# Row-minimum reduction of the masked attention scores on the Vector engine: its starting value, and a small write ahead of it

A Trainium2 kernel in raw Bass, reviewed for correctness before it was run.

## The reference

~~~python
import numpy as np
import jax
import jax.numpy as jnp
def _softmax(x, axis=-1):
    return jax.nn.softmax(x, axis=axis)
def _gelu(x):
    return jax.nn.gelu(x, approximate=True)
def _silu(x):
    return jax.nn.silu(x)
def _sigmoid(x):
    return jax.nn.sigmoid(x)
def _layernorm(x, axis=-1, eps=1e-05):
    m = jnp.mean(x, axis=axis, keepdims=True)
    v = jnp.var(x, axis=axis, keepdims=True)
    return (x - m) / jnp.sqrt(v + eps)
def _scatter_add(tgt, idx, src, axis=0):
    return tgt.at[idx].add(src)
def _segment_sum(src, seg, n):
    return jax.ops.segment_sum(src, seg, n)
kernel_name = 'mk_adj_preln_d2_adj_r2_726514'
def setup_inputs(seed: int=0):
    np.random.seed(seed)
    _w = jnp.asarray
    def _rec_inputs():
        import jax
        import jax.numpy as jnp
        _gk = jax.random.key(seed)
        x = 7.22e-05 + 1 * jax.random.normal(jax.random.fold_in(_gk, 1), (128, 128, 256), jnp.float32)
        _w = (1.0 + jnp.arange(128, dtype=jnp.float32)) ** (-0.5)
        _w = _w / _w.mean()
        _pij = jnp.clip(0.03125 * _w[:, None] * _w[None, :], 0.0, 1.0)
        _a = jax.random.uniform(jax.random.fold_in(_gk, 2), (128, 128, 128)) < _pij
        adj = _a.astype(jnp.int32)
        return (x, adj)
    x, adj = _rec_inputs()
    def _L0_gnn_setup():
        import jax, jax.numpy as jnp
        import numpy as np
        ALPHA = 0.2
        NEG_INF = -1000000000.0
        key = jax.random.key(seed)
        k1, k2, k3, k4 = jax.random.split(key, 4)
        B, N, IN, OUT = (8, 1024, 256, 32)
        graph_input = jax.random.normal(k1, (B, N, IN), dtype=jnp.float32)
        adj = jax.random.randint(k2, (B, N, N), 0, 2, dtype=jnp.int32)
        W_fc = jax.random.normal(k3, (OUT, IN), dtype=jnp.float32) * (1.0 / np.sqrt(IN))
        W_attn = jax.random.normal(k4, (1, 2 * OUT), dtype=jnp.float32) * (1.0 / np.sqrt(2 * OUT))
        return {'graph_input': graph_input, 'adj': adj, 'W_fc': W_fc, 'W_attn': W_attn}
    _L0_gnn_all = _L0_gnn_setup()
    _L0_gnn_in = {k: v for k, v in _L0_gnn_all.items() if k in ('W_fc', 'W_attn')}
    del _L0_gnn_all
    def _L1_gnn_setup():
        import jax, jax.numpy as jnp
        import numpy as np
        L = 3
        D = 256
        B, N = (8, 512)
        EPS = 1e-05
        def layernorm(x, gamma, beta):
            mu = jnp.mean(x, axis=-1, keepdims=True)
            var = jnp.var(x, axis=-1, keepdims=True)
            return (x - mu) * jax.lax.rsqrt(var + EPS) * gamma + beta
        key = jax.random.key(seed)
        ks = jax.random.split(key, 12)
        s = 1.0 / np.sqrt(D)
        node_features = jax.random.normal(ks[0], (B, N, D), dtype=jnp.float32)
        adjacency_matrix = jax.random.randint(ks[1], (B, N, N), 0, 2, dtype=jnp.int32)
        return {'node_features': node_features, 'adjacency_matrix': adjacency_matrix, 'attn_w': jax.random.normal(ks[2], (L, 2 * D), dtype=jnp.float32) * (1.0 / np.sqrt(2 * D)), 'attn_b': jax.random.normal(ks[3], (L,), dtype=jnp.float32) * 0.01, 'W1': jax.random.normal(ks[4], (L, D, 4 * D), dtype=jnp.float32) * s, 'b1': jnp.zeros((L, 4 * D), dtype=jnp.float32), 'W2': jax.random.normal(ks[5], (L, 4 * D, D), dtype=jnp.float32) * (1.0 / np.sqrt(4 * D)), 'b2': jnp.zeros((L, D), dtype=jnp.float32), 'g1': jnp.ones((L, D), dtype=jnp.float32), 'beta1': jnp.zeros((L, D), dtype=jnp.float32), 'g2': jnp.ones((L, D), dtype=jnp.float32), 'beta2': jnp.zeros((L, D), dtype=jnp.float32)}
    _L1_gnn_all = _L1_gnn_setup()
    _L1_gnn_in = {k: v for k, v in _L1_gnn_all.items() if k in ('attn_w', 'attn_b', 'W1', 'b1', 'W2', 'b2', 'g1', 'beta1', 'g2', 'beta2')}
    del _L1_gnn_all
    return {'x': x, 'adj': adj, 'L0_gnn_W_fc': _L0_gnn_in['W_fc'], 'L0_gnn_W_attn': _L0_gnn_in['W_attn'], 'L1_gnn_attn_w': _L1_gnn_in['attn_w'], 'L1_gnn_attn_b': _L1_gnn_in['attn_b'], 'L1_gnn_W1': _L1_gnn_in['W1'], 'L1_gnn_b1': _L1_gnn_in['b1'], 'L1_gnn_W2': _L1_gnn_in['W2'], 'L1_gnn_b2': _L1_gnn_in['b2'], 'L1_gnn_g1': _L1_gnn_in['g1'], 'L1_gnn_beta1': _L1_gnn_in['beta1'], 'L1_gnn_g2': _L1_gnn_in['g2'], 'L1_gnn_beta2': _L1_gnn_in['beta2']}
def reference(x, adj, L0_gnn_W_fc, L0_gnn_W_attn, L1_gnn_attn_w, L1_gnn_attn_b, L1_gnn_W1, L1_gnn_b1, L1_gnn_W2, L1_gnn_b2, L1_gnn_g1, L1_gnn_beta1, L1_gnn_g2, L1_gnn_beta2):
    import jax
    import jax.numpy as jnp
    def _L0_gnn_ref(graph_input, adj, W_fc, W_attn):
        import jax, jax.numpy as jnp
        import numpy as np
        ALPHA = 0.2
        NEG_INF = -1000000000.0
        h = jnp.einsum('bni,oi->bno', graph_input, W_fc)
        out_dim = W_fc.shape[0]
        a1 = W_attn[0, :out_dim]
        a2 = W_attn[0, out_dim:]
        f1 = jnp.einsum('bno,o->bn', h, a1)
        f2 = jnp.einsum('bno,o->bn', h, a2)
        scores = jax.nn.leaky_relu(f1[:, :, None] + f2[:, None, :], negative_slope=ALPHA)
        scores = jnp.where(adj == 0, NEG_INF, scores)
        attn = jax.nn.softmax(scores, axis=2)
        h_prime = jnp.einsum('bnm,bmi->bni', attn, graph_input)
        return jax.nn.elu(h_prime)
    def _L1_gnn_ref(node_features, adjacency_matrix, attn_w, attn_b, W1, b1, W2, b2, g1, beta1, g2, beta2):
        import jax, jax.numpy as jnp
        import numpy as np
        L = 3
        D = 256
        B, N = (8, 512)
        EPS = 1e-05
        def layernorm(x, gamma, beta):
            mu = jnp.mean(x, axis=-1, keepdims=True)
            var = jnp.var(x, axis=-1, keepdims=True)
            return (x - mu) * jax.lax.rsqrt(var + EPS) * gamma + beta
        n = adjacency_matrix.shape[-1]
        mask = adjacency_matrix.astype(jnp.float32) + jnp.eye(n, dtype=jnp.float32) > 0
        x = node_features
        d = x.shape[-1]
        for l in range(attn_w.shape[0]):
            si = x @ attn_w[l, :d]
            sj = x @ attn_w[l, d:]
            scores = si[:, :, None] + sj[:, None, :] + attn_b[l]
            scores = jnp.where(scores >= 0, scores, 0.2 * scores)
            scores = jnp.where(mask, scores, -jnp.inf)
            attn = jax.nn.softmax(scores, axis=-1)
            agg = jnp.einsum('bij,bjd->bid', attn, x)
            h = layernorm(x + agg, g1[l], beta1[l])
            ff = jax.nn.gelu(h @ W1[l] + b1[l], approximate=False) @ W2[l] + b2[l]
            x = layernorm(h + ff, g2[l], beta2[l])
        return x
    h = jnp.maximum(_layernorm(x, axis=-1), 0.0)
    x = x + _L0_gnn_ref(h, adj, L0_gnn_W_fc, L0_gnn_W_attn)
    h = jnp.maximum(_layernorm(x, axis=-1), 0.0)
    x = x + _L1_gnn_ref(h, adj, L1_gnn_attn_w, L1_gnn_attn_b, L1_gnn_W1, L1_gnn_b1, L1_gnn_W2, L1_gnn_b2, L1_gnn_g1, L1_gnn_beta1, L1_gnn_g2, L1_gnn_beta2)
    return x
_drawn_inputs = setup_inputs
def setup_inputs(seed=0):
    import zlib
    import numpy as np
    out = dict(_drawn_inputs(seed))
    spreads = {'L1_gnn_b1': (0.0, 0.1),
     'L1_gnn_b2': (0.0, 0.1),
     'L1_gnn_g1': (1.0, 0.2),
     'L1_gnn_beta1': (0.0, 0.1),
     'L1_gnn_g2': (1.0, 0.2),
     'L1_gnn_beta2': (0.0, 0.1)}
    factors = {'L1_gnn_attn_b': 64.0}
    for name, (base, spread) in spreads.items():
        noise = np.random.default_rng([zlib.crc32(name.encode()), seed]).standard_normal(out[name].shape)
        drawn = base * np.exp(spread * noise) if base else spread * noise
        out[name] = jnp.asarray(drawn.astype(out[name].dtype))
    for name, factor in factors.items():
        out[name] = (out[name] * factor).astype(out[name].dtype)
    return out
~~~

## The kernel before

This version passed the check below.

Parts that the change does not touch are left out, as marked.

~~~python
from contextlib import ExitStack
import concourse.bass as bass
from concourse import mybir
ALU = mybir.AluOpType
ACT = mybir.ActivationFunctionType
AX = mybir.AxisListType.X
F32 = mybir.dt.float32
F32R = mybir.dt.float32r
BF16 = mybir.dt.bfloat16
I32 = mybir.dt.int32
P = 128
T = 4
EPS = 1e-5
SLOPE = 0.2
RISE = (1.0 - SLOPE) / SLOPE
BIG = 2.0 ** 100
class Step:
    def __init__(self, s, off=0, off0=0):
        self.s, self.off, self.off0 = s, off, off0
    def nth(self, unit, per=1, j=None):
        return unit * per + (per if j is None else j) + self.off * per
    def nth0(self, group, per=1, j=None):
        return group * per + (per if j is None else j) + self.off0 * per
def build(nc, x, adj, w_fc, w_attn0, attn_w, attn_b, w1, b1, w2, b2, g1, beta1, g2, beta2, out):
    B, N, D = x.shape
    L = w1.shape[0]
    F = w1.shape[2]
    O = w_fc.shape[0]
    K1 = D // P
    C = F // P
    G = B // T
    CH = 8
    PER = L * CH
    FILL = 6
    LATE = 4
    U = L * G
    assert N == P and K1 == 2 and C == 8 and L == 3 and G % CH == 0
    def layer(n):
        return n % PER // CH
    def group(n):
        return n // PER * CH + n % CH
    x_u = x.rearrange("(g t) n d -> g n t d", t=T)
    adj_u = adj.rearrange("(g t) n m -> g n t m", t=T)
    out_u = out.rearrange("(g t) n d -> g n t d", t=T)
    xs_u = nc.dram_tensor("x_scratch", (L * G, P, T, D), F32, kind="Internal").ap()
    r_u = nc.dram_tensor("r_scratch", (G, P, T, D), F32, kind="Internal").ap()
    m_u = nc.dram_tensor("m_scratch", (G, P, T, P // 2), I32, kind="Internal").ap()
    ctx = ExitStack()
    with ctx:
        def sb(name, shape, dt=F32):
            return ctx.enter_context(nc.sbuf_tensor(name, shape, dt))
        def sem(name):
            return ctx.enter_context(nc.semaphore(name))
        w1_hi = sb("w1_hi", [P, L, K1, F], F32R)
        w1_lo = sb("w1_lo", [P, L, K1, F], F32R)
        w2_hi = sb("w2_hi", [P, L, C, D], F32R)
        w2_lo = sb("w2_lo", [P, L, C, D], F32R)
        b1_eff = sb("b1_eff", [P, L, C])
        g1_row = sb("g1_row", [P, L, D])
        bb_row = sb("bb_row", [P, L, D])
        g2_row = sb("g2_row", [P, L, D])
        beta2_row = sb("beta2_row", [P, L, D])
        aw_row = sb("aw_row", [P, L, 2 * D])
        ab_col = sb("ab_col", [P, L])
        g1_col = sb("g1_col", [P, L, K1])
        beta1_col = sb("beta1_col", [P, L, K1])
        b1_col = sb("b1_col", [P, L, C])
        a_col = sb("a_col", [O, 2])
        v_row = sb("v_row", [P, 2, D])
        ident = sb("ident", [P, P])
        ident_b = sb("ident_b", [P, P], BF16)
        eye_i = sb("eye_i", [P, P], I32)
        neg_half = sb("neg_half", [P, T])
        spare = sb("spare", [P, 2 + T])
        xb = [sb(f"xb{i}", [P, T, D]) for i in range(2)]
        hb = [sb(f"hb{i}", [P, T, D]) for i in range(2)]
        HC = C // 2
        with ExitStack() as stage:
            raw1 = [[stage.enter_context(nc.sbuf_tensor(f"raw1_{l}{k}", [P, F], F32)) for k in range(K1)]
                    for l in range(L)]
            raw2 = [[stage.enter_context(nc.sbuf_tensor(f"raw2_{l}{k}", [P, HC, D], F32)) for k in range(K1)]
                    for l in range(1)]
        g_hi = sb("g_hi", [P, C, T * P], F32R)
        g_lo = sb("g_lo", [P, C, T * P], F32R)
        zt_hi = sb("zt_hi", [P, K1, T * P], F32R)
        zt_lo = sb("zt_lo", [P, K1, T * P], F32R)
        e1 = sb("e1", [P, T, P])
        et = sb("et", [P, T, P])
        wfc = et[0:O, :, :].rearrange("p t m -> p (t m)")[:, 0:D]
        ub = sb("ub", [P, T, D])
        vb = sb("vb", [P, T, D])
        xo = sb("xo", [P, T, D])
        adj_i = sb("adj_i", [P, T, P], I32)
        m1 = [sb(f"m1_{i}", [P, T, P], BF16) for i in range(2)]
        m_new = sb("m_new", [P, T, P], BF16)
        dots = [sb(f"dots_{i}", [P, 2, T]) for i in range(2)]
        si = sb("si", [P, T])
        low = sb("low", [P, T])
        rsum = sb("rsum", [P, T])
        rinv = sb("rinv", [P, T])
        st1 = sb("st1", [P, T, 6])
        mv1 = sb("mv1", [P, T, 2])
        ve1 = sb("ve1", [P, T])
        rs1 = sb("rs1", [P, T])
        st2 = sb("st2", [P, T, 6])
        mv2 = sb("mv2", [P, T, 2])
        ve2 = sb("ve2", [P, T])
        rs2 = sb("rs2", [P, T])
        nm2 = sb("nm2", [P, T])
        nm1 = sb("nm1", [P, T])
        xin = [sb(f"xin{i}", [P, T, D]) for i in range(2)]
        h0 = [sb(f"h0_{i}", [P, T, D]) for i in range(2)]
        elu_r = sb("elu_r", [P, T, D])
        et0 = sb("et0", [P, T, P])
        e0 = sb("e0", [P, T, P])
        m0 = sb("m0", [P, T, P], BF16)
        dots0 = sb("dots0", [P, 2, T])
        si0 = sb("si0", [P, T])
        low0 = sb("low0", [P, T])
        rsum0 = sb("rsum0", [P, T])
        rinv0 = [sb(f"rinv0_{i}", [P, T]) for i in range(2)]
        st3 = sb("st3", [P, T, 6])
        mv3 = sb("mv3", [P, T, 2])
        ve3 = sb("ve3", [P, T])
        rs3 = sb("rs3", [P, T])
        nm3 = sb("nm3", [P, T])
        st4 = sb("st4", [P, T, 6])
        mv4 = sb("mv4", [P, T, 2])
        ve4 = sb("ve4", [P, T])
        rs4 = sb("rs4", [P, T])
        nm4 = sb("nm4", [P, T])
        late_rows = xin[1].rearrange("p t d -> p (t d)")
        bank = [ctx.enter_context(nc.psum_tensor(f"bank{i}", [P, 512], F32)) for i in range(4)]
        ps_y = bank[2:4]
        turn = [0, 2, 3, 1, 2, 0, 3, 1]
        fill_a, fill_z = (bank[0], bank[2]), (bank[3], bank[1])
        ps_s = ctx.enter_context(nc.psum_tensor("ps_s", [P, T * P], F32))
        ps_s0 = ctx.enter_context(nc.psum_tensor("ps_s0", [P, T * P], F32))
        ps_u = [ctx.enter_context(nc.psum_tensor(f"ps_u{i}", [P, 512], F32)) for i in range(2)]
        attn_in = sem("attn_in")
        const_in = sem("const_in")
        aw_in = sem("aw_in")
        rows_in = sem("rows_in")
        w_in = [sem(f"w_in{l}") for l in range(L)]
        late_in = sem("late_in")
        zeroed = sem("zeroed")
        ident_ready = sem("ident_ready")
        b1_ps = sem("b1_ps")
        v_ps = sem("v_ps")
        pro = sem("pro")
        w_hi_ready = sem("w_hi_ready")
        w1_ready = sem("w1_ready")
        w2_ready = sem("w2_ready")
        b1_ready = sem("b1_ready")
        adj_in = sem("adj_in")
        x_in = sem("x_in")
        y_out = sem("y_out")
        r_in = sem("r_in")
        m_in = sem("m_in")
        m_out = sem("m_out")
        h_out = sem("h_out")
        xin_in = sem("xin_in")
        x_odd_in = sem("x_odd_in")
        xr_in = sem("xr_in")
        r_out = sem("r_out")
        masks_sum = sem("masks_sum")
        masks_ready = sem("masks_ready")
        dots_ready = sem("dots_ready")
        scores_ready = sem("scores_ready")
        si_ready = sem("si_ready")
        above_ready = sem("above_ready")
        low_ready = sem("low_ready")
        e_ready = sem("e_ready")
        rinv_ready = sem("rinv_ready")
        et_ps = sem("et_ps")
        et_ready = sem("et_ready")
        agg_done = sem("agg_done")
        u_done = sem("u_done")
        st1_ready = sem("st1_ready")
        mv1_ready = sem("mv1_ready")
        ve1_ready = sem("ve1_ready")
# ... lines 182 to 269 left out
        def steps(eng, body, between):
# ... lines 271 to 279 left out
            for s in range(U - PER, U + 2):
                body(Step(s))
        def by_graph(eng, dst, src, other, op):
            for t in range(T):
                ins = eng.tensor_tensor(dst[:, t, :], src[:, t, :], other(t), op)
            return ins
        def affine(eng, st, u):
            l = layer(u)
# ... lines 288 to 290 left out
            eng.wait_ge(xo_scaled, st.nth(u))
            by_graph(eng, xo, xo, lambda t: beta2_row[:, l, :], ALU.add).then_inc(xo_shifted if last else xo_ready, 1)
        def residual(eng, st, u):
            if layer(u) == L - 1:
                eng.wait_ge(xo_shifted, st.nth0(group(u)))
                eng.wait_ge(r_in, 16 * st.nth0(group(u)))
                by_graph(eng, xo, xo, lambda t: xin[1][:, t, :], ALU.add).then_inc(xo_ready, 1)
        block = ctx.enter_context(nc.Block())
        @block.sync
# ... lines 300 to 564 left out
        def _(act):
# ... lines 566 to 584 left out
            def exps(e, scores, lows, sums):
                for t in range(T):
                    a = act.activation(e[:, t, :], scores[:, t * P:(t + 1) * P], ACT.Exp, bias=lows[:, t:t + 1],
                                       scale=-1.0, accum_out=sums[:, t:t + 1])
                return a
            def normed(dst, src, rs, nm, function):
                for t in range(T):
                    a = act.activation(dst[:, t, :], src[:, t, :], function, bias=nm[:, t:t + 1], scale=rs[:, t:t + 1])
                return a
            def body(st):
                s = st.s
                v0, v1, v2, v3 = early(s), middle(s), late(s), end(s)
                def turned0():
                    if v2 is not None:
                        act.wait_ge(et0_ps, st.nth0(v2))
                        if v2:
                            act.wait_ge(agg0_done, st.nth0(v2 - 1, T))
                        act.activation(et0.rearrange("p t m -> p (t m)"), ps_s0[:, :], ACT.Copy).then_inc(et0_ready, 1)
                def high_rows():
                    if live(s + 1):
                        act.wait_ge(zt_ps, st.nth(s + 1))
                        for k in range(K1):
                            src = fill_z[k] if s < 0 else ps_u[k]
                            act.activation(zt_hi[:, k, :], src[:, :], ACT.Copy).then_inc(zt_hi_ready, 1)
                def next_above():
                    if live(s + 2):
                        act.wait_ge(scores_ready, st.nth(s + 2))
                        act.wait_ge(si_ready, st.nth(s + 2))
                        above(e1, ps_s, si).then_inc(above_ready, 1)
                def first_above():
                    if v1 is not None:
                        act.wait_ge(scores0_ready, st.nth0(v1))
                        act.wait_ge(si0_ready, st.nth0(v1))
                        above(e0, ps_s0, si0).then_inc(above0_ready, 1)
                def next_exps():
                    if live(s + 2):
                        act.wait_ge(low_ready, st.nth(s + 2))
                        exps(e1, ps_s, low, rsum).then_inc(e_ready, 1)
                def first_exps():
                    if v1 is not None:
                        act.wait_ge(low0_ready, st.nth0(v1))
                        if v1:
                            act.wait_ge(et0_ps, st.nth0(v1 - 1))
                        exps(e0, ps_s0, low0, rsum0).then_inc(e0_ready, 1)
                def first_rows():
                    if v0 is not None:
                        act.wait_ge(nm4_ready, st.nth0(v0))
                        if v0 >= 2:
                            act.wait_ge(agg0_done, st.nth0(v0 - 2, T))
                        if v0 >= CH + 2:
                            act.wait_ge(h_out, 16 * st.nth0(v0 - 2 - CH))
                        normed(h0[v0 % 2], x_rows(v0), rs4, nm4, ACT.Relu).then_inc(h0_ready, 1)
                def second_norm():
                    if live(s - 1):
                        act.wait_ge(nm2_ready, st.nth(s - 1))
                        if live(s - 2):
                            act.wait_ge(y_out, 16 * st.nth(s - 2))
                        normed(xo, vb, rs2, nm2, ACT.Identity).then_inc(z2_ready, 1)
                def first_norm():
                    if early_norm(s):
                        act.wait_ge(nm1_ready, st.nth(s + 1))
                        normed(ub, ub, rs1, nm1, ACT.Identity).then_inc(z_ready, 1)
                def make_rows():
                    if v3 is not None:
                        act.wait_ge(nm3_ready, st.nth0(v3))
                        if v3 < CH and live(s + 1):
                            act.wait_ge(u_done, st.nth(s + 1))
                        normed(made(v3), elu_r, rs3, nm3, ACT.Relu).then_inc(x_made, 1)
                def elus():
                    if v2 is not None:
                        act.wait_ge(rinv0_ready, st.nth0(v2))
                        if v2:
                            act.wait_ge(r_out, 16 * st.nth0(v2 - 1))
                            act.wait_ge(x_made, st.nth0(v2 - 1))
                        for t in range(T):
                            if t % 2 == 0:
                                act.wait_ge(agg0_done, st.nth0(v2, T, t + 2))
                            src = ps_u[t // 2][:, t % 2 * D:(t % 2 + 1) * D]
                            act.activation(elu_r[:, t, :], src, ACT.Relu, scale=rinv0[v2 % 2][:, t:t + 1])
                            a = act.activation(src, src, ACT.Exp, scale=rinv0[v2 % 2][:, t:t + 1])
                            if t % 2 == 1:
                                a.then_inc(elu_parts, 1)
                def turned():
                    if live(s + 2):
                        act.wait_ge(et_ps, st.nth(s + 2))
                        if live(s + 1):
                            act.wait_ge(agg_done, st.nth(s + 1, T))
                        act.activation(et.rearrange("p t m -> p (t m)"), ps_s[:, :], ACT.Copy).then_inc(et_ready, 1)
                first_chunk = v3 is not None and v3 < CH
                if s < 0:
                    turned0()
                    next_above()
                    first_above()
                    first_norm()
                    next_exps()
                    first_exps()
                    high_rows()
                    first_rows()
                    make_rows()
                    elus()
                    turned()
                    if s == -4:
                        high_halves(0)
                    return
                if live(s):
                    for c in range(C):
                        act.wait_ge(ff1_done, st.nth(s, C, c + 1))
                        block_in = bank[turn[c]][:, :]
                        bias = b1_eff[:, layer(s), c:c + 1]
                        act.activation(g_hi[:, c, :], block_in, ACT.Gelu, bias=bias).then_inc(g_hi_ready, 1)
                        act.wait_ge(g_hi_ready, st.nth(s, C, c + 1))
                        act.activation(block_in, block_in, ACT.Gelu, bias=bias).then_inc(gelu_done, 1)
                        if c == 0:
                            next_above()
                        if c == 1:
                            turned0()
                else:
                    turned0()
                high_rows()
                first_above()
                if first_chunk:
                    make_rows()
                next_exps()
                first_exps()
                first_rows()
                if late_piece(s) is not None:
                    late_half(*late_piece(s))
                if first_chunk:
                    elus()
                    turned()
                    second_norm()
                    return
                second_norm()
                make_rows()
                elus()
                turned()
            steps(act, body, {})
        @block.vector
        def _(dve):
            done = [0]
            def link(ins):
                done[0] += 1
                ins.then_inc(pro, 1)
                dve.wait_ge(pro, done[0])
            link(dve.memset(neg_half[:, :], -0.5))
            dve.wait_ge(v_ps, 1)
            link(dve.tensor_copy(v_row.rearrange("p a d -> p (a d)"), ps_s[:, :]))
            def low_halves(l):
                for k in range(K1):
                    dve.wait_ge(w_hi_ready, 2 * (K1 * l + k) + 1)
                    dve.scalar_tensor_tensor(out=w1_lo[:, l, k, :], in0=raw1[l][k][:, :],
                                             scalar=g1_col[:, l, k:k + 1], in1=w1_hi[:, l, k, :].bitcast(F32),
                                             op0=ALU.mult, op1=ALU.subtract).then_inc(w1_ready, 1)
            def late_low_half(l, k, second):
                if not second:
                    dve.wait_ge(w_hi_ready, 2 * K1 * l + k + 1)
                    dve.scalar_tensor_tensor(out=w1_lo[:, l, k, :], in0=late_rows,
                                             scalar=g1_col[:, l, k:k + 1], in1=w1_hi[:, l, k, :].bitcast(F32),
                                             op0=ALU.mult, op1=ALU.subtract).then_inc(w1_ready, 1)
            def rows():
                dve.wait_ge(b1_ps, L)
                dve.tensor_tensor(b1_eff.rearrange("p l c -> p (l c)"), bank[3][:, 0:L * C],
                                  b1_col.rearrange("p l c -> p (l c)"), ALU.add).then_inc(b1_ready, 1)
                dve.wait_ge(rows_in, 16 * 5)
                link(dve.tensor_tensor(bb_row[:, :, :], bb_row[:, :, :], xo[:, 0:L, :], ALU.add))
                link(dve.tensor_scalar(beta2_row[:, L - 1, :], beta2_row[:, L - 1, :], -1.0, None, ALU.add))
            def row_lows(nth, u, e, scores, lows, above_done, ready):
                dve.wait_ge(above_done, nth(u))
                for t in range(T):
                    src = scores[:, t * P:(t + 1) * P]
                    ins = dve.tensor_tensor_reduce(src, src, e[:, t, :], -SLOPE, BIG, ALU.add, ALU.min,
                                                   lows[:, t:t + 1])
                ins.then_inc(ready, 1)
            def inverse_sums(nth, u, sums, inv, e_done, ready):
                dve.wait_ge(e_done, nth(u))
                dve.reciprocal(inv[:, :], sums[:, :]).then_inc(ready, 1)
            def row_dots(nth, u, dot, rows, vec, ready, junk, graphs=range(T)):
                for t in graphs:
                    for j in range(2):
                        if t:
                            dve.wait_ge(ready, nth(u, 2 * T, 2 * t + j - 1))
                        dve.tensor_tensor_reduce(junk[:, j, :], rows[:, t, :], vec(j), 1.0, 0.0,
                                                 ALU.mult, ALU.add, dot[:, j, t:t + 1]).then_inc(ready, 1)
            def statistics(rows, st_t, ready):
                for t in range(T):
                    ins = dve.bn_stats(st_t[:, t, :], rows[:, t, :])
                ins.then_inc(ready, 1)
            def moments(st_t, mv, mv_ready):
                for t in range(T):
                    ins = dve.bn_aggr(mv[:, t, :], st_t[:, t, :])
                ins.then_inc(mv_ready, 1)
            def variance(nth, u, mv, ve, mv_ready, ve_ready):
                dve.wait_ge(mv_ready, nth(u))
                dve.tensor_scalar(ve[:, :], mv[:, :, 1], EPS, None, ALU.add).then_inc(ve_ready, 1)
            def shift(nth, u, mv, rs, nm, rs_ready, nm_ready):
                dve.wait_ge(rs_ready, nth(u))
                dve.scalar_tensor_tensor(out=nm[:, :], in0=mv[:, :, 0], scalar=-1.0, in1=rs[:, :],
                                         op0=ALU.mult, op1=ALU.mult).then_inc(nm_ready, 1)
            def body(st):
                s = st.s
                v0, v1, v2, v3 = early(s), middle(s), late(s), end(s)
                def g_low(c):
                    if live(s):
                        dve.wait_ge(gelu_done, st.nth(s, C, c + 1))
                        dve.tensor_tensor(g_lo[:, c, :], bank[turn[c]][:, :], g_hi[:, c, :].bitcast(F32),
                                          ALU.subtract).then_inc(g_lo_ready, 1)
                def first_lows():
                    if v1 is not None:
                        row_lows(st.nth0, v1, e0, ps_s0, low0, above0_ready, low0_ready)
                junk = ub if s >= 0 else vb
                sums_early = v0 is not None and early_step(v0) < 0
                def mask_sums(v):
                    dve.wait_ge(adj_in, 16 * st.nth0(v))
                    if v:
                        dve.wait_ge(m_out, 16 * st.nth0(v - 1))
                    dve.tensor_tensor(m_new[:, :, :], adj_i[:, :, :],
                                      eye_i[:, :].unsqueeze(1).to_broadcast((P, T, P)), ALU.add).then_inc(masks_sum, 1)
                def next_dots(graphs):
                    if live(s + 3):
                        if graphs[0] == 0:
                            if s < 0:
                                dve.wait_ge(dots0_ready, st.nth0(v0, 2 * T))
                            if s + 3 < CH:
                                dve.wait_ge(x_made, st.nth0(s + 3))
                            else:
                                dve.wait_ge(x_in, 16 * st.nth(s + 3 - CH))
                            if s >= 0 and live(s + 1):
                                dve.wait_ge(h_scaled, st.nth(s + 1))
                                dve.wait_ge(zt_ps, st.nth(s + 1))
                        l3 = layer(s + 3)
                        row_dots(st.nth, s + 3, dots[(s + 3) % 2], xb[(s + 3) % 2],
                                 lambda j: aw_row[:, l3, j * D:(j + 1) * D], dots_ready, junk, graphs)
                def first_dots():
                    if v0 is not None:
                        dve.wait_ge(h0_ready, st.nth0(v0))
                        if live(s + 3) and s >= 0:
                            dve.wait_ge(dots_ready, st.nth(s + 3, 2 * T))
                        row_dots(st.nth0, v0, dots0, h0[v0 % 2], lambda j: v_row[:, j, :], dots0_ready, junk)
                def sum_rows():
                    if live(s + 1):
                        dve.wait_ge(rinv_ready, st.nth(s + 1))
                        if live(s):
                            dve.wait_ge(h_ready, st.nth(s))
                            dve.wait_ge(zt_ps, st.nth(s))
                        if live(s + 2):
                            dve.wait_ge(dots_ready, st.nth(s + 2, 2 * T))
                        if early(s - 1) is not None:
                            dve.wait_ge(dots0_ready, st.nth0(early(s - 1), 2 * T))
                        for t in range(T):
                            if t % 2 == 0:
                                dve.wait_ge(agg_done, st.nth(s + 1, T, t + 2))
                            ins = dve.scalar_tensor_tensor(
                                out=ub[:, t, :], in0=(fill_a if s < 0 else ps_u)[t // 2][:, t % 2 * D:(t % 2 + 1) * D],
                                scalar=rinv[:, t:t + 1], in1=xb[(s + 1) % 2][:, t, :], op0=ALU.mult, op1=ALU.add)
                        ins.then_inc(u_done, 1)
                        dve.wait_ge(u_done, st.nth(s + 1))
                        statistics(ub, st1, st1_ready)
                        dve.wait_ge(st1_ready, st.nth(s + 1))
                def first_variance():
                    if live(s + 1):
                        if not live(s):
                            dve.tensor_copy(spare[:, 2:2 + T], neg_half[:, :])
                        moments(st1, mv1, mv1_ready)
                        variance(st.nth, s + 1, mv1, ve1, mv1_ready, ve1_ready)
                def next_lows():
                    if live(s + 2):
                        row_lows(st.nth, s + 2, e1, ps_s, low, above_ready, low_ready)
                def next_heads():
                    if live(s + 3):
                        dve.wait_ge(dots_ready, st.nth(s + 3, 2 * T))
                        l3 = layer(s + 3)
                        dve.tensor_scalar(si[:, :], dots[(s + 3) % 2][:, 0, :], ab_col[:, l3:l3 + 1], RISE,
                                          ALU.add, ALU.mult).then_inc(si_ready, 1)
                def first_heads():
                    if v0 is not None:
                        dve.wait_ge(dots0_ready, st.nth0(v0, 2 * T))
                        dve.tensor_scalar(si0[:, :], dots0[:, 0, :], RISE, None, ALU.mult).then_inc(si0_ready, 1)
                def first_norm():
                    if early_norm(s):
                        shift(st.nth, s + 1, mv1, rs1, nm1, rs1_ready, nm1_ready)
                    elif live(s + 1):
                        dve.wait_ge(rs1_ready, st.nth(s + 1))
                        for t in range(T):
                            ins = dve.tensor_scalar(ub[:, t, :], ub[:, t, :], mv1[:, t, 0:1], rs1[:, t:t + 1],
                                                    ALU.subtract, ALU.mult)
                        ins.then_inc(z_ready, 1)
                def input_statistics():
                    if v0 is not None:
                        if v0 in (1, 3):
                            dve.wait_ge(x_odd_in, 16 * (v0 + 1) // 2)
                        else:
                            dve.wait_ge(xin_in, 16 * st.nth0(v0))
                        statistics(x_rows(v0), st4, st4_ready)
                        dve.wait_ge(st4_ready, st.nth0(v0))
                def input_variance():
                    if v0 is not None:
                        if not live(s):
                            dve.tensor_copy(spare[:, 2:2 + T], neg_half[:, :])
                        moments(st4, mv4, mv4_ready)
                        variance(st.nth0, v0, mv4, ve4, mv4_ready, ve4_ready)
                def made_variance():
                    if v3 is not None:
                        dve.wait_ge(x1_ready, st.nth0(v3))
                        statistics(elu_r, st3, st3_ready)
                        dve.wait_ge(st3_ready, st.nth0(v3))
                        dve.tensor_copy(spare[:, 2:2 + T], neg_half[:, :])
                        moments(st3, mv3, mv3_ready)
                        variance(st.nth0, v3, mv3, ve3, mv3_ready, ve3_ready)
                def low_rows():
                    if live(s + 1):
                        for k in range(K1):
                            dve.wait_ge(zt_hi_ready, st.nth(s + 1, K1, k + 1))
                            src = fill_z[k] if s < 0 else ps_u[k]
                            ins = dve.tensor_tensor(zt_lo[:, k, :], src[:, :], zt_hi[:, k, :].bitcast(F32),
                                                    ALU.subtract)
                        ins.then_inc(zt_lo_ready, 1)
                def next_inverses():
                    if live(s + 2):
                        inverse_sums(st.nth, s + 2, rsum, rinv, e_ready, rinv_ready)
                def first_inverses():
                    if v1 is not None:
                        inverse_sums(st.nth0, v1, rsum0, rinv0[v1 % 2], e0_ready, rinv0_ready)
                def input_shift():
                    if v0 is not None:
                        shift(st.nth0, v0, mv4, rs4, nm4, rs4_ready, nm4_ready)
                def made_shift():
                    if v3 is not None:
                        shift(st.nth0, v3, mv3, rs3, nm3, rs3_ready, nm3_ready)
                def elu_sums():
                    if v2 is not None:
                        for r in range(2):
                            dve.wait_ge(elu_parts, st.nth0(v2, 2, r + 1))
                            rows = elu_r[:, 2 * r:2 * r + 2, :].rearrange("p t d -> p (t d)")
                            ins = dve.scalar_tensor_tensor(out=rows, in0=ps_u[r][:, :], scalar=1.0, in1=rows,
                                                           op0=ALU.min, op1=ALU.add)
                        ins.then_inc(elu_sum, 1)
                def second_statistics():
                    if live(s - 1):
# ... lines 923 to 953 left out
                if live(s - 1):
# ... lines 955 to 957 left out
                    for r in range(2):
                        dve.wait_ge(ff2_done, st.nth(s - 1, T, 2 * r + 2))
                        dve.tensor_tensor(vb[:, 2 * r:2 * r + 2, :], ps_y[r].rearrange("p (t d) -> p t d", d=D),
                                          hb[(s - 1) % 2][:, 2 * r:2 * r + 2, :], ALU.add).then_inc(v_done, 1)
                if v3 is not None and v3 < CH:
                    g_low(0)
# ... lines 964 to 1040 left out
        def _(pool):
# ... lines 1042 to 1051 left out
            def take_waits(j):
                pool.tensor_tensor(spare[:, j:j + 1], neg_half[:, 0:1], neg_half[:, 0:1], ALU.mult)
            def inverse_root(nth, u, ve, rs, ve_ready, rs_ready):
                pool.wait_ge(ve_ready, nth(u))
                pool.tensor_tensor(rs[:, :], ve[:, :], neg_half[:, :], ALU.pow).then_inc(rs_ready, 1)
            def low_halves(l):
                for k in range(K1):
                    pool.wait_ge(w_hi_ready, 2 * (K1 * l + k) + 2)
                    for c in range(HC):
                        ins = pool.tensor_tensor(w2_lo[:, l, k * HC + c, :], raw2[l][k][:, c, :],
                                                 w2_hi[:, l, k * HC + c, :].bitcast(F32), ALU.subtract)
                    ins.then_inc(w2_ready, 1)
            def late_low_half(l, k, second):
                if second:
                    pool.wait_ge(w_hi_ready, 2 * K1 * l + K1 + k + 1)
                    for c in range(HC):
                        ins = pool.tensor_tensor(w2_lo[:, l, k * HC + c, :], xin[1][:, c, :],
                                                 w2_hi[:, l, k * HC + c, :].bitcast(F32), ALU.subtract)
                    ins.then_inc(w2_ready, 1)
            def body(st):
                s = st.s
# ... lines 1073 to 1076 left out
                def scaled_rows():
                    if live(s + 1):
# ... lines 1079 to 1084 left out
                        pool.wait_ge(h_scaled, st.nth(s + 1))
                        by_graph(pool, h, h, lambda t: bb_row[:, l, :], ALU.add).then_inc(h_ready, 1)
                def second_root():
                    if live(s - 1):
# ... lines 1089 to 1095 left out
                def mask():
                    if v1 is not None:
                        pool.wait_ge(masks_sum, st.nth0(v1))
                        take_waits(1)
                        pool.tensor_scalar(m_new[:, :, :], m_new[:, :, :], 0.0, -BIG,
                                           ALU.is_le, ALU.mult).then_inc(masks_ready, 1)
                def first_mask():
                    if v0 is not None:
# ... lines 1104 to 1106 left out
                        take_waits(0)
                        pool.tensor_scalar(m0[:, :, :], adj_i[:, :, :], 0.0, -BIG,
                                           ALU.is_equal, ALU.mult).then_inc(masks0_ready, 1)
                def residual_sum():
                    if v2 is not None:
                        pool.wait_ge(elu_sum, st.nth0(v2))
                        if v2 < CH:
                            pool.wait_ge(xr_in, 16 * st.nth0(v2))
                        by_graph(pool, elu_r, elu_r, lambda t: residual_x(v2)[:, t, :], ALU.add).then_inc(x1_ready, 1)
                if s < 0:
                    mask()
# ... lines 1118 to 1151 left out
_INS = ["x", "adj", "L0_gnn_W_fc", "L0_gnn_W_attn", "L1_gnn_attn_w", "L1_gnn_attn_b", "L1_gnn_W1", "L1_gnn_b1",
        "L1_gnn_W2", "L1_gnn_b2", "L1_gnn_g1", "L1_gnn_beta1", "L1_gnn_g2", "L1_gnn_beta2"]
def kernel(**inputs):
# ... lines 1155 to 1160 left out
    for name in _INS:
        a = np.ascontiguousarray(inputs[name])
        arrays[f"in_{name}"] = a
        args.append(nc.dram_tensor(f"in_{name}", a.shape, mb.dt.from_np(a.dtype), kind="ExternalInput").ap())
    out = nc.dram_tensor("out", inputs["x"].shape, mb.dt.float32, kind="ExternalOutput").ap()
# ... lines 1166 to 1169 left out
~~~

## The change

`row_lows` forms the scaled, leaky scores of one group in place in PSUM and takes each row's minimum, which the exponentials then use as their shift. The minimum now starts from `HUGE`, close to the top of fp32, so the start lies far above anything the mask can produce. A one-column `memset` into the scratch tensor `spare` separates the wait on the Scalar engine from the first reduction. Both users of the helper, the first graph layer and the later layers, get the same treatment.

~~~diff
--- before.py
+++ after.py
@@ -12,8 +12,9 @@
 T = 4
 EPS = 1e-5
 SLOPE = 0.2
 RISE = (1.0 - SLOPE) / SLOPE
+HUGE = 3.0e38
 BIG = 2.0 ** 100
 class Step:
     def __init__(self, s, off=0, off0=0):
         self.s, self.off, self.off0 = s, off, off0
@@ -749,11 +750,12 @@
                 link(dve.tensor_tensor(bb_row[:, :, :], bb_row[:, :, :], xo[:, 0:L, :], ALU.add))
                 link(dve.tensor_scalar(beta2_row[:, L - 1, :], beta2_row[:, L - 1, :], -1.0, None, ALU.add))
             def row_lows(nth, u, e, scores, lows, above_done, ready):
                 dve.wait_ge(above_done, nth(u))
+                dve.memset(spare[:, 2:3], 0.0)
                 for t in range(T):
                     src = scores[:, t * P:(t + 1) * P]
-                    ins = dve.tensor_tensor_reduce(src, src, e[:, t, :], -SLOPE, BIG, ALU.add, ALU.min,
+                    ins = dve.tensor_tensor_reduce(src, src, e[:, t, :], -SLOPE, HUGE, ALU.add, ALU.min,
                                                    lows[:, t:t + 1])
                 ins.then_inc(ready, 1)
             def inverse_sums(nth, u, sums, inv, e_done, ready):
                 dve.wait_ge(e_done, nth(u))
~~~

## The check

The check is the build for the chip, then a run in the instruction-level simulator with its race detector on. The run must end, and the outputs must be finite and agree with the reference within bounds. The ways it can end:

A. it passes
B. a data race: two accesses to the same memory (SBUF, PSUM or DRAM) that nothing orders, a PSUM bank conflict among them
C. a semaphore race: a wait that different increments can meet, or an increment or clear that is not ordered with a wait and can change what the wait sees
D. deadlock or hang: instructions wait on each other for ever, whether the build finds the cycle, the simulator stops, or the run times out
E. NaN or inf turns up in an output or on the way
F. wrong values: finite, but they differ from the reference by more than the check allows
G. a read of memory that was never written or still holds another tile's data, or an access out of bounds
H. the build refuses the kernel: no space, an operand or instruction that the hardware rules do not allow, or a check of the builder such as low-precision accumulation
I. the chip stops the program with an error

## The review, before the run

**Starting value.** Masked entries carry `-BIG`, that is -2^100. After the scale of `-SLOPE` they become about +2.5e29, and live entries are of ordinary size.
- The old start of 2^100 (1.27e30) was already above both, so 3.0e38 selects the same minimum.
- A fully masked row in the first layer still gets 2.5e29 as its minimum. Every exponential in it is then exp(0), which is the uniform row the reference gives.
- 3.0e38 is below the fp32 maximum of 3.4e38, so nothing overflows. Numerics and NaN look closed.

**Legality.** `spare` is fp32 `[P, 2 + T]`, so column 2 exists and is 4-byte aligned. `dve.memset` is already used on this engine. No space is added.

**Semaphores.** No increment or wait changes. The last reduction still carries `ins.then_inc(ready, 1)`, and the `memset` carries none. The counts of `low_ready` and `low0_ready` per step are as before, and there is no new cross-engine wait, so no new deadlock.

**Other users of `spare`.** Pool's `take_waits(j)` writes columns 0 and 1 only, so it does not overlap. Nothing reads column 2, so only write-after-write matters. The Vector engine's other writers are `dve.tensor_copy(spare[:, 2:2 + T], neg_half[:, :])` in `first_variance`, `input_variance` and `made_variance`.

**Same-engine order.** This kernel treats two Vector writes to the same bytes as needing a semaphore.
- `row_dots` waits with `nth(u, 2 * T, 2 * t + j - 1)`, which is exactly the previous write of `junk[:, j, :]`, two instructions back.
- `next_dots` waits on `dots0_ready`, and `first_dots` on `dots_ready`, before reusing `junk`.
- `sum_rows` waits on both before it overwrites `ub`.

The Trainium skill's Vector engine page likewise warns that the engine's drain between instructions is not a data-visibility fence.

The old `tensor_copy` writes obey the rule. Each is followed by `moments` and then `variance`, which waits on a later Vector increment (`mv1_ready`, `mv3_ready` or `mv4_ready`) before `spare` can be written again.

**The new write.** Nothing inside `row_lows` waits for its `memset`. The order to the next write of column 2 depends on what runs between calls. The helper serves `next_lows` and `first_lows`, and both `memset` the same column.

Suppose `next_lows` is followed directly by `first_lows`. The only wait between the two writes is then `above0_ready`, from the Scalar engine. In the `s < 0` branch that engine runs `next_above`, `first_above`, `first_norm`, `next_exps`. It raises `above0_ready` before it waits on `low_ready` in `next_exps`. So `above0_ready` does not prove that the first `memset` has finished.

At s = -2 and s = -1, `next_lows` is live (s + 2 is 0 and 1) and first-layer groups are in flight, so both calls should run in one step.

A second exposure is a `memset` followed by `first_variance` or `input_variance` with no Vector self-wait between. Those copies run only when `not live(s)`, which is so in the fill steps. `made_variance` is safe, because it waits on `st3_ready` just before its copy.

In steady state the calls lie far apart. `next_above` follows the Gelu of block 0 and `first_above` follows all eight blocks. Self-waits on `dots_ready`, `u_done` or `mv1_ready` probably fall between.

The call order of the fill branch is not shown. The Scalar engine pairs `next_above` with `first_above` and `next_exps` with `first_exps`, which suggests the two `row_lows` calls are adjacent too.

**Least trusted place.** `dve.memset(spare[:, 2:3], 0.0)`: one shared column, two callers, no completion wait.

Chances: A 0.41, B 0.52, C 0.01, D 0.01, E 0.01, F 0.02, G 0.01, H 0.01, I 0.00

Forecast: B

## The result

The version failed with a data race.

~~~text
RaceCondition: Single-core race (core 0)
WRITE(spare) without proper synchronization with prior op WRITE(spare) which is DVE instruction #183, but this WRITE is only synchronized with DVE instructions through #181.
Prior Instruction I-21871 : DVE Memset wait:S[above_ready]>=1 out=[dt.float32@spare_set+2:[[6, 128], [1, 1]]] mode=Const constant=0 
Current Instruction I-21877 : DVE Memset wait:S[above0_ready]>=4 out=[dt.float32@spare_set+2:[[6, 128], [1, 1]]] mode=Const constant=0 
~~~

## The repair

A later version passed the same check. Against the failing version:

~~~diff
--- before.py
+++ after.py
@@ -66,19 +66,19 @@
         g1_col = sb("g1_col", [P, L, K1])
         beta1_col = sb("beta1_col", [P, L, K1])
         b1_col = sb("b1_col", [P, L, C])
         a_col = sb("a_col", [O, 2])
         v_row = sb("v_row", [P, 2, D])
         ident = sb("ident", [P, P])
         ident_b = sb("ident_b", [P, P], BF16)
         eye_i = sb("eye_i", [P, P], I32)
         neg_half = sb("neg_half", [P, T])
-        spare = sb("spare", [P, 2 + T])
+        spare = sb("spare", [P, 4 + T])
         xb = [sb(f"xb{i}", [P, T, D]) for i in range(2)]
         hb = [sb(f"hb{i}", [P, T, D]) for i in range(2)]
         HC = C // 2
         with ExitStack() as stage:
             raw1 = [[stage.enter_context(nc.sbuf_tensor(f"raw1_{l}{k}", [P, F], F32)) for k in range(K1)]
                     for l in range(L)]
             raw2 = [[stage.enter_context(nc.sbuf_tensor(f"raw2_{l}{k}", [P, HC, D], F32)) for k in range(K1)]
                     for l in range(1)]
         g_hi = sb("g_hi", [P, C, T * P], F32R)
@@ -743,21 +743,21 @@
                                              scalar=g1_col[:, l, k:k + 1], in1=w1_hi[:, l, k, :].bitcast(F32),
                                              op0=ALU.mult, op1=ALU.subtract).then_inc(w1_ready, 1)
             def rows():
                 dve.wait_ge(b1_ps, L)
                 dve.tensor_tensor(b1_eff.rearrange("p l c -> p (l c)"), bank[3][:, 0:L * C],
                                   b1_col.rearrange("p l c -> p (l c)"), ALU.add).then_inc(b1_ready, 1)
                 dve.wait_ge(rows_in, 16 * 5)
                 link(dve.tensor_tensor(bb_row[:, :, :], bb_row[:, :, :], xo[:, 0:L, :], ALU.add))
                 link(dve.tensor_scalar(beta2_row[:, L - 1, :], beta2_row[:, L - 1, :], -1.0, None, ALU.add))
-            def row_lows(nth, u, e, scores, lows, above_done, ready):
+            def row_lows(nth, u, taken, e, scores, lows, above_done, ready):
                 dve.wait_ge(above_done, nth(u))
-                dve.memset(spare[:, 2:3], 0.0)
+                dve.memset(taken, 0.0)
                 for t in range(T):
                     src = scores[:, t * P:(t + 1) * P]
                     ins = dve.tensor_tensor_reduce(src, src, e[:, t, :], -SLOPE, HUGE, ALU.add, ALU.min,
                                                    lows[:, t:t + 1])
                 ins.then_inc(ready, 1)
             def inverse_sums(nth, u, sums, inv, e_done, ready):
                 dve.wait_ge(e_done, nth(u))
                 dve.reciprocal(inv[:, :], sums[:, :]).then_inc(ready, 1)
             def row_dots(nth, u, dot, rows, vec, ready, junk, graphs=range(T)):
@@ -786,19 +786,19 @@
                 s = st.s
                 v0, v1, v2, v3 = early(s), middle(s), late(s), end(s)
                 def g_low(c):
                     if live(s):
                         dve.wait_ge(gelu_done, st.nth(s, C, c + 1))
                         dve.tensor_tensor(g_lo[:, c, :], bank[turn[c]][:, :], g_hi[:, c, :].bitcast(F32),
                                           ALU.subtract).then_inc(g_lo_ready, 1)
                 def first_lows():
                     if v1 is not None:
-                        row_lows(st.nth0, v1, e0, ps_s0, low0, above0_ready, low0_ready)
+                        row_lows(st.nth0, v1, spare[:, 3 + T:4 + T], e0, ps_s0, low0, above0_ready, low0_ready)
                 junk = ub if s >= 0 else vb
                 sums_early = v0 is not None and early_step(v0) < 0
                 def mask_sums(v):
                     dve.wait_ge(adj_in, 16 * st.nth0(v))
                     if v:
                         dve.wait_ge(m_out, 16 * st.nth0(v - 1))
                     dve.tensor_tensor(m_new[:, :, :], adj_i[:, :, :],
                                       eye_i[:, :].unsqueeze(1).to_broadcast((P, T, P)), ALU.add).then_inc(masks_sum, 1)
                 def next_dots(graphs):
@@ -844,19 +844,19 @@
                         dve.wait_ge(st1_ready, st.nth(s + 1))
                 def first_variance():
                     if live(s + 1):
                         if not live(s):
                             dve.tensor_copy(spare[:, 2:2 + T], neg_half[:, :])
                         moments(st1, mv1, mv1_ready)
                         variance(st.nth, s + 1, mv1, ve1, mv1_ready, ve1_ready)
                 def next_lows():
                     if live(s + 2):
-                        row_lows(st.nth, s + 2, e1, ps_s, low, above_ready, low_ready)
+                        row_lows(st.nth, s + 2, spare[:, 2 + T:3 + T], e1, ps_s, low, above_ready, low_ready)
                 def next_heads():
                     if live(s + 3):
                         dve.wait_ge(dots_ready, st.nth(s + 3, 2 * T))
                         l3 = layer(s + 3)
                         dve.tensor_scalar(si[:, :], dots[(s + 3) % 2][:, 0, :], ab_col[:, l3:l3 + 1], RISE,
                                           ALU.add, ALU.mult).then_inc(si_ready, 1)
                 def first_heads():
                     if v0 is not None:
                         dve.wait_ge(dots0_ready, st.nth0(v0, 2 * T))
~~~

## Which parts matter

Each of these was run through the same check:

- only the part of the repair at lines 75 to 75 (from `spare = sb("spare", [P, 2 + T])`) of the failing version: failed with a data race, as before
- only the part of the repair at lines 795 to 795 (from `row_lows(st.nth0, v1, e0, ps_s0, low0, above0_ready, low0_ready)`) of the failing version: was refused by the build ("IndexError: slice (Some(7), Some(8), None) for dimension 1 is out of range [0, 6] for [128, 6] /   line 1041, in _: steps(dve, body, {-3: lambda: dve.wait_ge(aw_in, 16 * 2), -1: rows}) /   line 275, in steps: body(Step(s))")
- only the part of the repair at lines 853 to 853 (from `row_lows(st.nth, s + 2, e1, ps_s, low, above_ready, low_ready)`) of the failing version: was refused by the build ("IndexError: slice (Some(6), Some(7), None) for dimension 1 is out of range [0, 6] for [128, 6] /   line 1041, in _: steps(dve, body, {-3: lambda: dve.wait_ge(aw_in, 16 * 2), -1: rows}) /   line 275, in steps: body(Step(s))")
- the repair without its part at lines 75 to 75 (from `spare = sb("spare", [P, 2 + T])`) of the failing version: was refused by the build ("IndexError: slice (Some(7), Some(8), None) for dimension 1 is out of range [0, 6] for [128, 6] /   line 1041, in _: steps(dve, body, {-3: lambda: dve.wait_ge(aw_in, 16 * 2), -1: rows}) /   line 275, in steps: body(Step(s))")

## Why

**The lines.** The change put `dve.memset(spare[:, 2:3], 0.0)` into `row_lows`, with no increment and no wait after it. Two call sites use the helper, `next_lows` and `first_lows`, so both write the same column of `spare`.

**The message.** Both instructions it names are `DVE Memset` into `spare_set+2`, that is column 2.
- The prior one carries `S[above_ready]>=1`. `nth(u)` is u + 1 with no offset, so this is `next_lows` with u = 0. Since it passes `s + 2`, the step is s = -2.
- The current one carries `S[above0_ready]>=4`. `nth0(v1)` is v1 + 1, so this is `first_lows` with v1 = 3.
- Their numbers, I-21871 and I-21877, leave room for the four reductions (T = 4) and little else. The two calls are therefore back to back.

**Why nothing orders them.** The only wait between the two writes is `above0_ready`, which the Scalar engine raises. In its `s < 0` branch that engine runs `next_above()`, `first_above()`, `first_norm()`, then `next_exps()`. `first_above` waits on `scores0_ready` and `si0_ready`, then raises `above0_ready`.

The first Scalar wait that proves `next_lows` finished is `low_ready`, in `next_exps`, which comes later. So even with `above0_ready` the second write is ordered after Vector work only through #181, while the prior memset is #183. Which instruction #181 is cannot be read from the code shown.

The version before had no such conflict. Its two calls wrote different memory: `ps_s` and `low` in one, `ps_s0` and `low0` in the other.

**The repair.** It widens `spare` to `4 + T` columns and passes each caller its own column as `taken`. `next_lows` gets `spare[:, 2 + T:3 + T]` (column 6) and `first_lows` gets `spare[:, 3 + T:4 + T]` (column 7).

The adjacent memsets no longer touch a common byte, so the conflict itself is gone and not merely hidden. Both columns also lie outside `spare[:, 2:2 + T]`, which the variance helpers write with `tensor_copy`. Successive calls from the same site still share a column. The passing check shows them ordered, presumably by Vector self-waits in between, such as those on `dots0_ready`, `mv4_ready` or `u_done`.

**What the runs of parts decide.**
- The wider `spare` alone fails with the same race, because both calls still write column 2.
- Either call-site change alone is refused by the build with an `IndexError`, because `spare` then ends at column 5.
- The repair without the wider `spare` is refused in the same way.

So the width is needed only to make the new columns exist, and the separate columns remove the race. The signature change in `row_lows` and `dve.memset(taken, 0.0)` were not run alone. They are what carries the column to the write.

**Not involved.** `HUGE` stays in the passing version. So does a memset at that place.

**Not settled.** Whether the memset would also have raced with the `tensor_copy` writes of columns 2 to 5 is not shown, since the tool message names one conflict only. Giving only one of the two callers a new column was not run. Nor was an increment and self-wait after the memset.

## On a chip

Probably only the checker objects: both writes put 0.0 into the same column, so either order leaves the same bytes, and no line shown reads that column. This rests on the code as printed, some of which is left out; no chip run is shown.

## The review in hindsight

The review was right in letter, place and mechanism. The deciding step was comparing the two engines' orders: "It raises `above0_ready` before it waits on `low_ready` in `next_exps`." This shows that the one wait between the two memsets proves nothing about the first. The review also placed the event at s = -2 or s = -1, and the wait value `above_ready>=1` puts it at s = -2.

That the two calls are adjacent was inferred from the Scalar engine's pairing, because the Vector engine's call order is left out. The instruction numbers in the message bear it out.

The second exposure it named, against the `tensor_copy` writes, is neither confirmed nor refuted by the run.

## What to carry to other kernels

When a helper gains a write to shared scratch, list every pair of its call sites that can run back to back and find the wait that proves the first write complete. A semaphore raised by another engine counts only if that engine had first waited, directly or through a chain of waits, on the write itself or on a later compute instruction or a drain of the writing engine. Sharing the Vector engine did not order these two writes under this checker, even though both write the same constant and nothing is seen to read it. Giving each call site its own bytes removes the conflict between the sites; successive calls from one site still need something that orders them.
